# A change to a kernel

A Trainium2 kernel in Tile. Each change is traced through the code before it is run; then its result is given, and at the end why.

## The inputs

From the reference program:

~~~python
kernel_name = 'mk_prb_d1_jaxref_r4_4aa810'
~~~

The reference program's inputs, by name, type and shape:

~~~text
L0_attn_hidden_states: float32 [4, 1024, 512]
L0_attn_Wq: float32 [512, 2048]
L0_attn_bq: float32 [2048]
L0_attn_Wcmp: float32 [512, 1]
L0_attn_bcmp: float32 [1]
L0_attn_Wk: float32 [512, 128]
L0_attn_bk: float32 [128]
L0_attn_Wv: float32 [512, 128]
L0_attn_bv: float32 [128]
L0_attn_Wlk: float32 [512, 2048]
L0_attn_blk: float32 [2048]
L0_attn_Wlv: float32 [512, 2048]
L0_attn_blv: float32 [2048]
L0_attn_qn_w: float32 [128]
L0_attn_kn_w: float32 [128]
L0_attn_Wo: float32 [2048, 512]
L0_attn_bo: float32 [512]
L0_ffn_input2: float32 [512, 512]
L0_ffn_scale: float32 []
L0_ffn_scale1: float32 []
~~~

## The kernel

This version passes the check below. Parts that the changes do not touch are left out, as marked.

~~~python
import math
from contextlib import ExitStack
import numpy as np
import concourse.bass as bass
import concourse.tile as tile
from concourse import mybir
from concourse.bass import ds, ts
from concourse.masks import make_identity
from concourse._compat import with_exitstack
F32 = mybir.dt.float32
BF16 = mybir.dt.bfloat16
U32 = mybir.dt.uint32
AF = mybir.ActivationFunctionType
ALU = mybir.AluOpType
AX = mybir.AxisListType
P = 128
D = 128
RATIO = 4
ROPE = 64
HALF = ROPE // 2
BLK = 32
NB = P // BLK
EPS_LN = 1e-5
EPS_RMS = 1e-6
NEG = -1e30
TAKEN = 3e38
TAKEN_FROM = 1e38
# ... lines 28 to 56 left out
):
    nc = tc.nc
    B, S, HID = hidden.shape
    NH = Wq.shape[1] // D
    KK = HID // P
    NCH = S // P
    NU = NH // 2
    NE = P // RATIO
    NT = B * NCH
    NN = NT * NU
    assert S // RATIO <= 2 * P and NU == 8 and HID == 512
    const = ctx.enter_context(tc.tile_pool(name="const", bufs=1))
    work = ctx.enter_context(tc.tile_pool(name="work", bufs=2))
    dram = ctx.enter_context(tc.tile_pool(name="dram", bufs=2, space=bass.MemoryType.DRAM))
    psum = ctx.enter_context(tc.tile_pool(name="psum", bufs=2, space=bass.MemoryType.PSUM))
    def blocks(v):
        return v.rearrange("p (b i) -> p b i", i=BLK)
    def scratch(name, shape=(P, 512), dtype=F32):
        return work.tile(list(shape), dtype, tag="scratch", name=name, bufs=2)
    def pp(name):
        return psum.tile([P, 512], F32, tag="pp", name=name, bufs=2)
    ctx.enter_context(tc.manual_schedule())
    x_tiles, angles = {}, {}
    def load_x(t, purpose):
        b, c = divmod(t, NCH)
        xt = work.tile([P, HID], F32, tag="x", name=f"x_{purpose}_{t}")
        nc.sync.dma_start(xt, hidden[b, ts(c, P), :])
        x_tiles[purpose, t] = xt
    def load_angles(t):
        c = t % NCH
        cs = work.tile([P, ROPE], F32, tag="cs", name=f"cs_{t}")
        nc.sync.dma_start(cs, rope[ts(c, P), :])
        cse = work.tile([NE, ROPE], F32, tag="cse", name=f"cse_{t}")
        nc.sync.dma_start(
            cse, rope.rearrange("(n r) f -> n r f", r=RATIO)[ts(c, NE), RATIO - 1, :]
        )
        angles[t] = (cs, cse)
    wqk_sb = [const.tile([P, KK, 512], F32, name=f"wqk_{u}") for u in range(NU)]
    wlv_sb = [const.tile([P, KK, 256], F32, name=f"wlv_{u}") for u in range(NU)]
    wo_sb = [const.tile([P, 2, HID], F32, name=f"wo_{u}") for u in range(NU)]
    def load_wqk(u, engine):
        for i, w in enumerate((Wq, Wlk)):
            engine.dma_start(
                wqk_sb[u][:, :, ts(i, 256)], w[:, ts(u, 256)].rearrange("(k p) n -> p k n", p=P)
            )
    def load_wlv(u, engine):
        engine.dma_start(wlv_sb[u], Wlv[:, ts(u, 256)].rearrange("(k p) n -> p k n", p=P))
    def load_wo(u, engine):
        engine.dma_start(wo_sb[u], Wo[ts(u, 256), :].rearrange("(h p) n -> p h n", p=P))
    wkv_sb = const.tile([P, KK, 2 * D + 1], F32, name="wkv_sb")
    bias_f = work.tile([P, 1024], F32, tag="probT", name="bias_f", bufs=1)[0:BLK, 0:512]
    bkv_sb = const.tile([NE, 2 * D], F32, name="bkv_sb")
    norm_w = const.tile([P, 2, D], F32, name="norm_w")
    bcmp_sb = const.tile([P, 1], F32, name="bcmp_sb")
    scales = const.tile([P, 2], F32, name="scales")
    blv_n = work.tile([P, 2, P], F32, tag="cT", name="blv_n", bufs=1)[0:NH, 0, :]
    load_x(0, "norm")
    nc.vector.memset(bias_f, 0.0)
    nc.scalar.dma_start(bias_f[0:NU, 0:256], bq.rearrange("(u n) -> u n", u=NU))
    nc.scalar.dma_start(bias_f[0:NU, 256:512], blk.rearrange("(u n) -> u n", u=NU))
    load_wqk(0, nc.sync)
    with nc.allow_non_contiguous_dma(reason="512 words once"):
        nc.scalar.dma_start(
            wkv_sb[:, :, 2 * D : 2 * D + 1], Wcmp.rearrange("(k p) o -> p k o", p=P)
        )
    nc.sync.dma_start(wkv_sb[:, :, 0:D], Wk.rearrange("(k p) n -> p k n", p=P))
    nc.sync.dma_start(wkv_sb[:, :, D : 2 * D], Wv.rearrange("(k p) n -> p k n", p=P))
    nc.scalar.dma_start(norm_w[:, 0, :], qn_w.partition_broadcast(P))
    nc.scalar.dma_start(norm_w[:, 1, :], kn_w.partition_broadcast(P))
    nc.scalar.dma_start(bcmp_sb, bcmp.partition_broadcast(P))
    load_wqk(1, nc.sync)
    load_angles(0)
    nc.scalar.dma_start(bkv_sb[:, 0:D], bk.partition_broadcast(NE))
    nc.scalar.dma_start(bkv_sb[:, D : 2 * D], bv.partition_broadcast(NE))
    load_x(1, "norm")
    load_wqk(2, nc.sync)
    load_wlv(0, nc.sync)
    load_wlv(1, nc.sync)
    load_wlv(2, nc.sync)
    load_angles(1)
    def late_loads():
        nc.scalar.dma_start(blv_n, blv.rearrange("(h d) -> h d", h=NH))
        nc.scalar.dma_start(scales[:, 0:1], scale.partition_broadcast(P))
        nc.scalar.dma_start(scales[:, 1:2], scale1.partition_broadcast(P))
    bias_b = const.tile([P, 512], BF16, name="bias_b")
    nc.vector.memset(bias_b, 0.0)
    nhalf = const.tile([P, 4], F32, name="nhalf")
    nc.vector.memset(nhalf, -0.5)
    logits = const.tile([P, BLK], F32, name="logits")
    nc.vector.memset(logits, 0.0)
    picks = const.tile([P, NE], F32, name="picks")
    ident = const.tile([P, P], F32, name="ident")
    make_identity(nc, ident)
    inv = const.tile([P, 1], F32, name="inv")
    sel = const.tile([P, NU], BF16, name="sel")
    mask_b = const.tile([P, 2 * P + NE], BF16, name="mask_b")
    bo_sb = const.tile([P, HID], F32, name="bo_sb")
    blvT = const.tile([P, NH], F32, name="blvT")
    def small_constants():
        nc.vector.tensor_scalar(
            norm_w[:, 0, :], norm_w[:, 0, :], 1.0 / math.sqrt(D), None, ALU.mult
        )
        part = work.tile([P, 1024], F32, tag="probB", name="part", bufs=1).bitcast(BF16)
        part = part[0:BLK, 0:512]
        nc.vector.tensor_copy(bias_b[0:BLK, :], bias_f)
        nc.vector.tensor_tensor(bias_f, bias_f, bias_b[0:BLK, :], ALU.subtract)
        nc.vector.tensor_copy(part, bias_f)
        nc.vector.tensor_copy(bias_b[BLK : 2 * BLK, :], part)
        nc.vector.tensor_tensor(bias_f, bias_f, part, ALU.subtract)
        nc.vector.tensor_copy(bias_b[2 * BLK : 3 * BLK, :], bias_f)
        nc.vector.tensor_tensor(
            sel, ident[:, 0:NU], ident[:, BLK : BLK + NU], ALU.add
        )
        nc.vector.tensor_tensor(
            sel, sel, ident[:, 2 * BLK : 2 * BLK + NU], ALU.add
        )
    def pick_tokens():
        nc.gpsimd.memset(picks, 1.0)
        for base, step, mult in ((0, -RATIO, 1), (RATIO - 1, RATIO, -1)):
            nc.gpsimd.affine_select(
                out=picks,
                in_=picks,
                compare_op=ALU.is_ge,
                fill=0.0,
                base=base,
                pattern=[[step, NE]],
                channel_multiplier=mult,
            )
    def masks():
        mask_f = scratch("mask_f")
        nc.gpsimd.memset(mask_f[:, 0 : 2 * P + NE], 0.0)
        for cols, step, base, mult in (
            (ds(0, P), 1, 0, -1),
            (ds(P, P), -1, 0, 1),
            (ds(2 * P, NE), -RATIO, 1 - RATIO, 1),
        ):
            n = NE if step == -RATIO else P
            nc.gpsimd.affine_select(
                out=mask_f[:, cols],
                in_=mask_f[:, cols],
                compare_op=ALU.is_ge,
                fill=NEG,
                base=base,
                pattern=[[step, n]],
                channel_multiplier=mult,
            )
        nc.vector.tensor_copy(mask_b, mask_f[:, 0 : 2 * P + NE])
    def late_constants():
        nc.scalar.dma_start(bo_sb, bo.partition_broadcast(P))
        nc.vector.tensor_tensor(inv, scales[:, 0:1], scales[:, 1:2], ALU.mult)
        nc.vector.reciprocal(inv, inv)
        bp = pp("blvT_ps")
        nc.tensor.transpose(bp[:, 0:NH], blv_n, ident[:NH, :NH])
        nc.scalar.activation(blvT, bp[:, 0:NH], AF.Copy, scale=0.5)
    first_row = {}
    def load_first_row(u):
        row = work.tile([P, 1024], F32, tag="probB", name=f"first_row_{u}", bufs=1)[:, 0:512]
        for i, w in enumerate((Wq, Wlk)):
            nc.sync.dma_start(row[:, ts(i, 256)], w[0, ts(u, 256)].partition_broadcast(P))
        first_row[u] = row
    def fold_first_row(u):
        w = wqk_sb[u]
        nc.vector.tensor_tensor(
            w, w, first_row.pop(u).unsqueeze(1).to_broadcast([P, KK, 512]), ALU.subtract
        )
        for i, bias in enumerate((bq, blk)):
            nc.sync.dma_start(
                w[0:1, 0, ts(i, 256)], bias[ts(u, 256)].partition_broadcast(1)
            )
    def quantize(dst, src, scalar, tag, m=None):
        v = scratch(f"qv_{tag}") if tag[0] == "x" else src
        if m is None:
            m = scratch(f"qm_{tag}")
        nc.vector.tensor_scalar(v, src, scalar, None, ALU.mult)
        nc.vector.tensor_scalar(
            m.bitcast(U32), v.bitcast(U32), 0x7F800000, None, ALU.bitwise_and
        )
        nc.vector.tensor_scalar(m, m, FP8_MIN_NORMAL, 1.5 * 2.0**20, ALU.max, ALU.mult)
        nc.gpsimd.tensor_tensor(v, v, m, ALU.add)
        yield
        nc.gpsimd.tensor_tensor(v, v, m, ALU.subtract)
        yield
        nc.gpsimd.tensor_scalar(m, v, FP8_OVERFLOW, 0.0, ALU.mult, ALU.mult)
        yield
        nc.gpsimd.tensor_tensor(dst, v, m, ALU.add)
        yield
    w2_sb = const.tile([P, KK, HID], BF16, name="w2_sb")
    w2_raw = [wo_sb[NU // 2 + k][:, 0, :] for k in range(KK)]
    def round_w2():
        for k in range(KK):
            spare = wo_sb[NU // 2 + k][:, 1, :]
            yield from quantize(w2_sb[:, k, :], w2_raw[k], scales[:, 1:2], f"w2_{k}", spare)
    def rstd_of(ss, n, mul, eps, name):
        r = work.tile([P, 4], F32, tag="rstd", name=name, bufs=4)
        r = r[: ss.shape[0], 0:n]
        nc.gpsimd.tensor_scalar(r, ss, mul, eps, ALU.mult, ALU.add)
        nc.gpsimd.tensor_tensor(r, r, nhalf[: ss.shape[0], 0:n], ALU.pow)
        return r
    def square_sum(acc, src, name):
        junk = work.tile([P, D], BF16, tag="junk", name=f"junk_{name}", bufs=1)
        nc.scalar.activation(junk[: src.shape[0]], src, AF.Square, accum_out=acc)
    def rotate(th, cs, nh, a, name):
        p = th.shape[0]
        a = a.rearrange("p (h t f) -> p h t f", h=nh, t=2)
        bb = work.tile([p, nh, 2, HALF], F32, tag=f"ropeb{nh}", name=f"rb_{name}", bufs=1)
        x12 = th[:, :, 0:ROPE].rearrange("p h (t f) -> p h t f", t=2)
        def wide(v):
            return v.unsqueeze(1).unsqueeze(1).to_broadcast([p, nh, 2, HALF])
        nc.gpsimd.tensor_tensor(bb, x12, wide(cs[:, HALF:ROPE]), ALU.mult)
        yield
        nc.vector.tensor_tensor(a, x12, wide(cs[:, 0:HALF]), ALU.mult)
        yield
        nc.vector.tensor_tensor(x12[:, :, 0, :], a[:, :, 0, :], bb[:, :, 1, :], ALU.subtract)
        nc.vector.tensor_tensor(x12[:, :, 1, :], a[:, :, 1, :], bb[:, :, 0, :], ALU.add)
    entries = {}
    chunks = {}
    def chunk_prep(t):
        b, c = divmod(t, NCH)
        xt = x_tiles.pop(("norm", t))
        if c == 0:
            entries[b] = (
                work.tile([P, 2 * P], F32, tag="ckT", name=f"ckT_{b}"),
                work.tile([P, 2, D], F32, tag="cv", name=f"cv_{b}"),
            )
        ckT, cv = entries[b]
        st = work.tile([P, 8], F32, tag="lnst", name=f"lnst_{t}")
        nc.vector.bn_stats(st[:, 0:6], xt)
        nc.vector.bn_aggr(st[:, 6:8], st[:, 0:6])
        r = rstd_of(st[:, 7:8], 1, 1.0, EPS_LN, f"lnr_{t}")
        yield "A0"
        if c == 0:
            nc.gpsimd.memset(cv, 0.0)
        yield "B0"
        xn = None
        if t:
            off = work.tile([P, 2], F32, tag="off", name=f"off_{t}")
            nc.gpsimd.tensor_scalar(off[:, 0:1], st[:, 6:7], -1.0, None, ALU.mult)
            nc.scalar.activation(
                xt, xt, AF.Identity, bias=off[:, 0:1], scale=1.0, accum_out=off[:, 1:2]
            )
            nc.gpsimd.tensor_scalar(off[:, 1:2], off[:, 1:2], 1.0 / HID, None, ALU.mult)
        else:
            xn = scratch(f"xn_{t}")
            nc.vector.tensor_scalar(xn, xt, st[:, 6:7], r, ALU.subtract, ALU.mult)
        yield "A1"
        if t:
            xn = scratch(f"xn_{t}")
            nc.vector.tensor_scalar(xn, xt, off[:, 1:2], r, ALU.subtract, ALU.mult)
        yield "B1"
        xp = pp(f"xp_{t}")
        for k in range(KK):
            nc.tensor.transpose(xp[:, ts(k, P)], xn[:, ts(k, P)], ident)
        yield "A2"
        xnT = work.tile([P, KK + 1, P], F32, tag="xnT", name=f"xnT_{t}")
        nc.scalar.copy(xnT[:, 0:KK, :].rearrange("p k s -> p (k s)"), xp)
        if t:
            nc.scalar.copy(xnT[:, KK, :], xp[:, 0:P])
            nc.vector.memset(xnT[0:1, KK, :], 1.0)
        chunks[t] = xnT
        yield "B2"
        yp = pp(f"yp_{t}")
        for k in range(KK):
            nc.tensor.matmul(
                yp[:, 0 : 2 * D + 1],
                xnT[:, k, :],
                wkv_sb[:, k, :],
                start=(k == 0),
                stop=(k == KK - 1),
            )
        yield "A3"
        y = scratch(f"y_{t}")[:, 0 : 2 * D + 1]
        nc.scalar.copy(y[:, 0 : 2 * D], yp[:, 0 : 2 * D])
        nc.gpsimd.memset(y[:, 2 * D : 2 * D + 1], 1.0)
        nc.vector.tensor_scalar(
            logits[:, 0:1], yp[:, 2 * D : 2 * D + 1], bcmp_sb, None, ALU.add
        )
        row = work.tile([P, 2, BLK], F32, tag="row", name=f"row_{t}", bufs=1)
        red = work.tile([P, BLK // RATIO], F32, tag="red", name=f"red_{t}", bufs=1)
        nc.vector.transpose(row[:, 0, :], logits)
        fours = row[:, 0, :].rearrange("p (n r) -> p n r", r=RATIO)
        nc.vector.tensor_reduce(red, fours, AX.X, ALU.max)
        nc.vector.tensor_tensor(
            fours, fours, red.unsqueeze(2).to_broadcast([P, BLK // RATIO, RATIO]), ALU.subtract
        )
        nc.scalar.activation(row[:, 0, :], row[:, 0, :], AF.Exp)
        yield "B3"
        yield "A4"
        spread_w = work.tile([P, NE], F32, tag="spread", name=f"spread_{t}", bufs=1)
        nc.vector.transpose(row[:, 1, :], row[:, 0, :])
        nc.vector.tensor_scalar(spread_w, picks, row[:, 1, 0:1], None, ALU.mult)
        yield "B4"
        ep = pp(f"ep_{t}")
        nc.tensor.matmul(ep[0:NE, 0 : 2 * D + 1], spread_w, y, start=True, stop=True)
        yield "A5"
        total = work.tile([NE, 1], F32, tag="total", name=f"total_{t}", bufs=1)
        kv = work.tile([NE, 2, D], F32, tag="kv", name=f"kv_{t}", bufs=1)
        nc.vector.reciprocal(total, ep[0:NE, 2 * D : 2 * D + 1])
        nc.vector.scalar_tensor_tensor(
            kv.rearrange("p h d -> p (h d)"),
            ep[0:NE, 0 : 2 * D],
            total,
            bkv_sb,
            ALU.mult,
            ALU.add,
        )
        yield "B5"
        g, o = divmod(c * NE, P)
        nc.scalar.copy(cv[o : o + NE, g, :], kv[:, 1, :])
        ess = work.tile([NE, 1], F32, tag="ess", name=f"ess_{t}", bufs=1)
        square_sum(ess, kv[:, 0, :], f"e{t}")
        er = rstd_of(ess, 1, 1.0 / D, EPS_RMS, f"er_{t}")
        yield "A6"
        yield "B6"
        ck = kv[:, 0:1, :]
        nc.vector.scalar_tensor_tensor(
            ck[:, 0, :], ck[:, 0, :], er, norm_w[0:NE, 1, :], ALU.mult, ALU.mult
        )
        ra = work.tile([NE, ROPE], F32, tag="ra_e", name=f"ra_e{t}", bufs=1)
        rotation = rotate(ck, angles[t][1], 1, ra, f"e{t}")
        next(rotation)
        next(rotation)
        yield "A7"
        for _ in rotation:
            pass
        yield "B7"
        cp = pp(f"cp_{t}")
        nc.tensor.transpose(cp[:, 0:NE], ck[:, 0, :], ident[:NE, :NE])
        yield "A8"
        nc.scalar.copy(ckT[:, ts(c, NE)], cp[:, 0:NE])
        yield "B8"
    def chunk_eight(t):
        yield
        xt, xnT = x_tiles["sum", t], chunks[t]
        x8 = work.tile([P, KK * P], BF16, tag="x8", name=f"x8_{t}", bufs=1)
        src = xnT[:, 0:KK, :].rearrange("p k s -> p (k s)")
        yield from quantize(x8, src, scales[:, 0:1], f"x_{t}")
        yield
        fp = pp(f"fp_{t}")
        for k in range(KK):
            nc.tensor.matmul(
                fp, x8[:, ts(k, P)], w2_sb[:, k, :], start=(k == 0), stop=(k == KK - 1)
            )
        yield
        f = scratch(f"f_{t}")
        nc.vector.scalar_tensor_tensor(f, fp, inv, bo_sb, ALU.mult, ALU.add)
        nc.gpsimd.tensor_tensor(xt, xt, f, ALU.add)
    units = {}
    def place(n):
        return divmod(n, NU)
    def queries(n):
        t, u = place(n)
        xnT = chunks[t]
        qp = psum.tile([P, 512], F32, tag="qp", name=f"qp_{n}")
        for k in range(KK):
            nc.tensor.matmul(
                qp,
                xnT[:, k if k or not t else KK, :],
                wqk_sb[u][:, k, :],
                start=(k == 0),
                stop=(t > 0 and k == KK - 1),
            )
        if not t:
            nc.tensor.matmul(
                qp, sel[:, u : u + 1].to_broadcast([P, P]), bias_b, start=False, stop=True
            )
        ss = work.tile([P, 4], F32, tag="ss", name=f"ss_{n}")
        units[n] = {"qp": qp, "ss": ss}
    def squares(n, heads):
        w = units[n]
        for i in heads:
            square_sum(w["ss"][:, i : i + 1], w["qp"][:, ts(i, D)], f"{n}_{i}")
    def spread(n):
        w = units[n]
        w["r"] = rstd_of(w["ss"], 4, 1.0 / D, EPS_RMS, f"r_{n}")
    def normalize(n):
        w = units[n]
        qp, r = w.pop("qp"), w["r"]
        th = work.tile([P, 4, D], F32, tag="th", name=f"th_{n}", bufs=1)
        for i in range(4):
            nc.vector.scalar_tensor_tensor(
                th[:, i, :],
                qp[:, ts(i, D)],
                r[:, i : i + 1],
                norm_w[:, i // 2, :],
                ALU.mult,
                ALU.mult,
            )
        thb = work.tile([P, NB, 2, 2 * BLK], F32, tag="thb", name=f"thb_{n}", bufs=1)
        spare = thb.rearrange("p b t x -> p (b t x)")[:, 0 : 4 * ROPE]
        w["rotation"] = rotate(th, angles[place(n)[0]][0], 4, spare, f"{n}")
        next(w["rotation"])
        w["th"], w["thb"] = th, thb
    def go_on_rotating(n):
        next(units[n]["rotation"])
    def end_rotation(n):
        for _ in units[n].pop("rotation"):
            pass
    def by_dma(n):
        return NU <= n < NN - 1
    def turn_keys_here(n):
        w = units[n]
        th = w.pop("th")
        w.pop("thb")
        w["tq"] = tq = pp(f"tq_{n}")
        for i in range(4):
            nc.tensor.transpose(tq[:, ts(i, P)], th[:, i, :], ident)
    def keep_keys(n):
        w = units[n]
        tq = w.pop("tq").rearrange("p (t g a i) -> p t g a i", t=2, g=2, a=NB)
        qT, lkT = key_tiles(n)
        nc.scalar.copy(qT.rearrange("p a (i g) -> p g a i", g=2), tq[:, 0])
        nc.scalar.copy(lkT.rearrange("p a (g i) -> p g a i", g=2), tq[:, 1])
    def key_tiles(n):
        w = units[n]
        qT = work.tile([P, NB, 2 * BLK], F32, tag="qT", name=f"qT_{n}", bufs=3)
        lkT = work.tile([P, NB, 2 * BLK], F32, tag="lkT", name=f"lkT_{n}", bufs=NU + 3)
        w["qT"], w["lkT"] = qT.rearrange("p a (i g) -> p (a i) g", g=2), lkT
        return qT, lkT
    def turn_keys(n):
        w = units[n]
        th = w.pop("th").rearrange("p g (b i) -> p b g i", i=BLK)
        thb = w.pop("thb")
        nc.vector.transpose(
            thb[:, :, 0, :].rearrange("p b (i g) -> p b g i", g=2), th[:, :, 0:2, :]
        )
        nc.vector.transpose(
            thb[:, :, 1, :].rearrange("p b (g i) -> p b g i", g=2), th[:, :, 2:4, :]
        )
        turned = dram.tile([NB, NB, BLK, 4 * BLK], F32, tag="qk", name=f"qk_{n}")
        for a in range(NB):
            nc.sync.dma_start(
                turned[a].rearrange("b j x -> j b x"),
                thb[ds(a * BLK, BLK)].rearrange("p b t x -> p b (t x)"),
            )
        w["turned"] = turned
    def fetch_keys(n):
        w = units[n]
        turned = w.pop("turned").rearrange("a b j (t x) -> t (b j) a x", t=2)
        for tile_, of in zip(key_tiles(n), (0, 1)):
            nc.sync.dma_start(tile_, turned[of])
    def values_of(n):
        t, u = place(n)
        xnT = chunks[t]
        vp = pp(f"vp_{n}")
        for k in range(KK):
            nc.tensor.matmul(
                vp[:, 0:256],
                xnT[:, k, :],
                wlv_sb[u][:, k, :],
                start=(k == 0),
                stop=(k == KK - 1),
            )
        units[n]["vp"] = vp
    def keep_values(n):
        w = units[n]
        lv = work.tile([P, 2, D], F32, tag="lv", name=f"lv_{n}", bufs=NU + 2)
        nc.scalar.copy(lv.rearrange("p h d -> p (h d)"), w.pop("vp")[:, 0:256])
        w["lv"] = lv
    probs = [work.tile([P, 512], F32, name=f"prob_{h}", bufs=1) for h in range(2)]
    def columns(n):
        t, _ = place(n)
        c = t % NCH
        lo = 0 if c else P
        m = (c + 1) * NE
        return c, m, ds(lo, 2 * P - lo), ds(2 * P, m)
    def scores(n, h):
        t, _ = place(n)
        c, m, loc, spa = columns(n)
        w = units[n]
        qT, lkT = w["qT"], w["lkT"]
        ckT, _ = entries[t // NCH]
        if not h:
            w["sc"] = psum.tile([P, 2, 512], F32, tag="sc", name=f"sc_{n}", bufs=1)
# ... lines 530 to 543 left out
    def weigh(n):
# ... lines 545 to 547 left out
        top = work.tile([P, 2, 8], F32, tag="top", name=f"top_{n}")
        neg = [
            [
                work.tile([P, 1], F32, tag=f"neg_{h}_{part}", name=f"neg_{h}_{part}_{n}")
# ... lines 552 to 555 left out
        tot = work.tile([P, 2, 2], F32, tag="tot", name=f"tot_{n}")
        taken = work.tile([P, 2, 2 * P], BF16, tag="taken", name=f"taken_{n}", bufs=1)
# ... lines 558 to 594 left out
        w.update(tot=tot, taken=taken)
# ... lines 596 to 615 left out
    def settle_window(n):
        _, _, loc, _ = columns(n)
        tot = units[n].pop("tot")
        for h in range(2):
            nc.scalar.mul(probs[h][:, loc], probs[h][:, loc], tot[:, h, 0:1])
    def parts_of(n):
        c, m, _, _ = columns(n)
        return range(0 if c else 1, 3 if m <= P else 4)
    def of_heads(tile_, n):
        g = 2 * len(parts_of(n))
        return tile_[:, 0 : NB * g * BLK].rearrange("p (b g i) -> p b g i", g=g, i=BLK)
    def turn(n):
        parts = parts_of(n)
        g = len(parts)
        pb = work.tile([P, 1024], F32, tag="probB", name=f"probB_{n}", bufs=1)
        pb = of_heads(pb, n)
        for h in range(2):
            prob = probs[h]
            nc.vector.transpose(
                pb[:, :, ds(h * g, g), :],
                prob[:, parts[0] * P : (parts[-1] + 1) * P].rearrange(
                    "p (g b i) -> p b g i", b=NB, i=BLK
                ),
            )
        turned = dram.tile([P, 1024], F32, tag="pr", name=f"pr_{n}")
        turned = turned[:, 0 : NB * 2 * g * BLK]
        nc.sync.dma_start(turned, pb.rearrange("p b g i -> p (b g i)"))
        units[n]["pr"] = turned
# ... lines 644 to 656 left out
    def keep_turned(n):
        w, g = units[n], len(parts_of(n))
        probT = work.tile([P, 1024], F32, tag="probT", name=f"probT_{n}", bufs=1)
        probT = of_heads(probT, n)
        for h, tp in enumerate(w.pop("tp")):
            nc.scalar.copy(
                probT[:, :, ds(h * g, g), :],
                tp.rearrange("p (g a i) -> p a g i", a=NB, i=BLK),
            )
        w["probT"] = probT
    def fetch(n):
        probT = work.tile([P, 1024], F32, tag="probT", name=f"probT_{n}", bufs=1)
        probT = of_heads(probT, n)
        turned = units[n].pop("pr").rearrange("(a j) (b x) -> b j a x", a=NB, b=NB)
        for b in range(NB):
            nc.sync.dma_start(
                probT[ds(b * BLK, BLK)].rearrange("j a g i -> j a (g i)"), turned[b]
            )
        units[n]["probT"] = probT
    def values(n):
        t, _ = place(n)
        _, cv = entries[t // NCH]
        w, parts = units[n], parts_of(n)
        cp = psum.tile([P, 2, P], F32, tag="ctx", name=f"cp_{n}", bufs=1)
        probT = w.pop("probT")
        for h in range(2):
            for i in parts:
                if i < 2:
                    v = (w if i else units[n - NU])["lv"][:, h, :]
                else:
                    v = cv[:, i - 2, :]
                nc.tensor.matmul(
                    blocks(cp[:, h, :]),
                    v,
                    probT[:, :, h * len(parts) + i - parts[0], :],
                    start=(i == parts[0]),
                    stop=(i == parts[-1]),
                )
        w["cp"] = cp
    def keep_context(n):
        _, u = place(n)
        w = units[n]
        cT = work.tile([P, 2, P], F32, tag="cT", name=f"cT_{n}", bufs=1)
        cp = w.pop("cp")
# ... lines 701 to 710 left out
    def to_output(n):
        t, u = place(n)
        b, c = divmod(t, NCH)
        if u == 0:
            outs[t] = psum.tile([P, HID], F32, tag="out", name=f"op_{t}", bufs=1)
        op, cT = outs[t], units[n].pop("cT")
        for h in range(2):
            nc.tensor.matmul(
                op,
                cT[:, h, :],
                wo_sb[u][:, h, :],
                start=(u == 0 and h == 0),
                stop=(u == NU - 1 and h == 1),
            )
        if u == NU - 1:
            xt = x_tiles.pop(("sum", t))
            nc.vector.tensor_tensor(xt, xt, op, ALU.add)
            nc.sync.dma_start(out[b, ts(c, P), :], xt)
    running = []
    def steps(n=1):
        for g in running:
            for _ in range(n):
                next(g, None)
    def until(g, step):
        for at in g:
            if at == step:
                break
    def for_unit(n, *todo):
        if 0 <= n < NN:
            for f, *more in todo:
                f(n, *more)
    warm = pp("warm")
    for _ in range(12):
        nc.tensor.matmul(warm, bias_b[:, 0:P], bias_b, start=True, stop=True)
    first, rounding = chunk_prep(0), round_w2()
    until(first, "A1")
    until(first, "B2")
    small_constants()
    pick_tokens()
    masks()
    for s in range(-3, NN + 2):
        t, u = place(s)
        if s == -2 or u == 7 and 0 <= t and t + 2 < NT:
            running = [*running[-2:], chunk_prep(t + 2)]
        if u == 3 and 0 <= t < NT:
            load_x(t, "sum")
        if u == 5 and 0 <= t < NT:
            running = [*running[-2:], chunk_eight(t)]
        if u == 4 and 0 <= t and t + 2 < NT:
            load_x(t + 2, "norm")
# ... lines 761 to 766 left out
        if s < 0:
            until(first, ("B3", "B6", "B8")[s + 3])
# ... lines 769 to 772 left out
        if by_dma(s):
            turn(s)
        steps()
        for_unit(s + 3, (squares, (0, 1, 2, 3)), (spread,))
        for_unit(s - 2, (to_output,))
        steps()
        for_unit(s + 2, (end_rotation,))
        if s + 2 >= NU:
            for_unit(s + 2, (turn_keys,))
        for_unit(s + 1, (values_of,))
        if not by_dma(s):
            for_unit(s, (turn_here,))
        for_unit(s - 1, (values,))
        if by_dma(s):
            fetch(s)
        else:
            for_unit(s, (keep_turned,))
        if s + 2 >= NU:
            for_unit(s + 2, (fetch_keys,))
        for_unit(s + 1, (keep_values,))
# ... lines 793 to 796 left out
        if s < NU:
            if s == -2:
                late_loads()
            if s == -1:
                late_constants()
                for k in range(KK):
                    nc.scalar.dma_start(w2_raw[k], input2[ts(k, P), :])
            if 0 <= s < KK:
# ... lines 805 to 815 left out
_INS = [
# ... lines 817 to 821 left out
_OUTS = [((4, 1024, 512), "float32")]
def _constants(seq):
    freq = np.float32(1.0) / np.float32(10000.0) ** (
        np.arange(HALF, dtype=np.float32) * np.float32(2.0 / ROPE)
    )
    ang = np.arange(seq, dtype=np.float32)[:, None] * freq[None, :]
    rope = np.concatenate([np.cos(ang), np.sin(ang)], axis=1).astype(np.float32)
    r = np.arange(P) % 32
    rows = [(r // 3 == s) for s in range(3)] + [(r % 3 == k) for k in range(3)]
    return {"rope": rope, "rows": np.stack(rows, axis=1).astype(np.float32)}
def kernel(**inputs):
# ... lines 833 to 838 left out
    for name, a in given.items():
        arrays[f"in_{name}_dram"] = a
        args.append(
            nc.dram_tensor(
# ... lines 843 to 845 left out
    for i, (shape, dtype) in enumerate(_OUTS):
        dt = mybir.dt.from_np(np.dtype(dtype))
        args.append(nc.dram_tensor(f"out_{i}_dram", shape, dt, kind="ExternalOutput").ap())
# ... lines 849 to 853 left out
~~~

## The check

Each version is built for the chip and then run in the instruction-level simulator with its race detector on. The run must end, and the outputs must be finite and agree with the reference within bounds. A version can fail by a data race, a semaphore race, a deadlock, NaN or inf, wrong values, a read of memory that it has not written, or a refusal by the build. The simulator fills memory that was never written with NaN and refuses most reads of bytes that still belong to an earlier tile. Tile gives a tile its slot at its first write; tiles of one tag take their slots in the order in which the code first writes them, while other ready work may be reordered; a deadlock over slots is found when the kernel is built.

## Change 1, to the kernel above

~~~diff
--- before.py
+++ after.py
@@ -77,20 +77,19 @@
         return psum.tile([P, 512], F32, tag="pp", name=name, bufs=2)
     ctx.enter_context(tc.manual_schedule())
     x_tiles, angles = {}, {}
-    def load_x(t, purpose):
+    def load_x(t, purpose, extra=False):
         b, c = divmod(t, NCH)
-        xt = work.tile([P, HID], F32, tag="x", name=f"x_{purpose}_{t}")
+        if extra:
+            xt = scratch(f"x_{purpose}_{t}")
+        else:
+            xt = work.tile([P, HID], F32, tag="x", name=f"x_{purpose}_{t}")
         nc.sync.dma_start(xt, hidden[b, ts(c, P), :])
         x_tiles[purpose, t] = xt
     def load_angles(t):
         c = t % NCH
         cs = work.tile([P, ROPE], F32, tag="cs", name=f"cs_{t}")
         nc.sync.dma_start(cs, rope[ts(c, P), :])
-        cse = work.tile([NE, ROPE], F32, tag="cse", name=f"cse_{t}")
-        nc.sync.dma_start(
-            cse, rope.rearrange("(n r) f -> n r f", r=RATIO)[ts(c, NE), RATIO - 1, :]
-        )
-        angles[t] = (cs, cse)
+        angles[t] = cs
     wqk_sb = [const.tile([P, KK, 512], F32, name=f"wqk_{u}") for u in range(NU)]
     wlv_sb = [const.tile([P, KK, 256], F32, name=f"wlv_{u}") for u in range(NU)]
     wo_sb = [const.tile([P, 2, HID], F32, name=f"wo_{u}") for u in range(NU)]
@@ -103,9 +102,10 @@
         engine.dma_start(wlv_sb[u], Wlv[:, ts(u, 256)].rearrange("(k p) n -> p k n", p=P))
     def load_wo(u, engine):
         engine.dma_start(wo_sb[u], Wo[ts(u, 256), :].rearrange("(h p) n -> p h n", p=P))
-    wkv_sb = const.tile([P, KK, 2 * D + 1], F32, name="wkv_sb")
+    wkv_sb = const.tile([P, KK, 2 * D], F32, name="wkv_sb")
+    wcmp_sb = const.tile([P, HID], F32, name="wcmp_sb")
     bias_f = work.tile([P, 1024], F32, tag="probT", name="bias_f", bufs=1)[0:BLK, 0:512]
-    bkv_sb = const.tile([NE, 2 * D], F32, name="bkv_sb")
+    bkv_sb = const.tile([P, 2 * D], F32, name="bkv_sb")
     norm_w = const.tile([P, 2, D], F32, name="norm_w")
     bcmp_sb = const.tile([P, 1], F32, name="bcmp_sb")
     scales = const.tile([P, 2], F32, name="scales")
@@ -115,10 +115,7 @@
     nc.scalar.dma_start(bias_f[0:NU, 0:256], bq.rearrange("(u n) -> u n", u=NU))
     nc.scalar.dma_start(bias_f[0:NU, 256:512], blk.rearrange("(u n) -> u n", u=NU))
     load_wqk(0, nc.sync)
-    with nc.allow_non_contiguous_dma(reason="512 words once"):
-        nc.scalar.dma_start(
-            wkv_sb[:, :, 2 * D : 2 * D + 1], Wcmp.rearrange("(k p) o -> p k o", p=P)
-        )
+    nc.scalar.dma_start(wcmp_sb, Wcmp.rearrange("f o -> (f o)").partition_broadcast(P))
     nc.sync.dma_start(wkv_sb[:, :, 0:D], Wk.rearrange("(k p) n -> p k n", p=P))
     nc.sync.dma_start(wkv_sb[:, :, D : 2 * D], Wv.rearrange("(k p) n -> p k n", p=P))
     nc.scalar.dma_start(norm_w[:, 0, :], qn_w.partition_broadcast(P))
@@ -126,8 +123,8 @@
     nc.scalar.dma_start(bcmp_sb, bcmp.partition_broadcast(P))
     load_wqk(1, nc.sync)
     load_angles(0)
-    nc.scalar.dma_start(bkv_sb[:, 0:D], bk.partition_broadcast(NE))
-    nc.scalar.dma_start(bkv_sb[:, D : 2 * D], bv.partition_broadcast(NE))
+    nc.scalar.dma_start(bkv_sb[:, 0:D], bk.partition_broadcast(P))
+    nc.scalar.dma_start(bkv_sb[:, D : 2 * D], bv.partition_broadcast(P))
     load_x(1, "norm")
     load_wqk(2, nc.sync)
     load_wlv(0, nc.sync)
@@ -142,9 +139,8 @@
     nc.vector.memset(bias_b, 0.0)
     nhalf = const.tile([P, 4], F32, name="nhalf")
     nc.vector.memset(nhalf, -0.5)
-    logits = const.tile([P, BLK], F32, name="logits")
-    nc.vector.memset(logits, 0.0)
-    picks = const.tile([P, NE], F32, name="picks")
+    ones = const.tile([P, BLK], F32, name="ones")
+    nc.vector.memset(ones, 1.0)
     ident = const.tile([P, P], F32, name="ident")
     make_identity(nc, ident)
     inv = const.tile([P, 1], F32, name="inv")
@@ -170,18 +166,6 @@
         nc.vector.tensor_tensor(
             sel, sel, ident[:, 2 * BLK : 2 * BLK + NU], ALU.add
         )
-    def pick_tokens():
-        nc.gpsimd.memset(picks, 1.0)
-        for base, step, mult in ((0, -RATIO, 1), (RATIO - 1, RATIO, -1)):
-            nc.gpsimd.affine_select(
-                out=picks,
-                in_=picks,
-                compare_op=ALU.is_ge,
-                fill=0.0,
-                base=base,
-                pattern=[[step, NE]],
-                channel_multiplier=mult,
-            )
     def masks():
         mask_f = scratch("mask_f")
         nc.gpsimd.memset(mask_f[:, 0 : 2 * P + NE], 0.0)
@@ -268,26 +252,19 @@
         yield
         nc.vector.tensor_tensor(x12[:, :, 0, :], a[:, :, 0, :], bb[:, :, 1, :], ALU.subtract)
         nc.vector.tensor_tensor(x12[:, :, 1, :], a[:, :, 1, :], bb[:, :, 0, :], ALU.add)
+    GC = P // NE
     entries = {}
     chunks = {}
+    tokens = {}
+    pooled = {}
     def chunk_prep(t):
-        b, c = divmod(t, NCH)
         xt = x_tiles.pop(("norm", t))
-        if c == 0:
-            entries[b] = (
-                work.tile([P, 2 * P], F32, tag="ckT", name=f"ckT_{b}"),
-                work.tile([P, 2, D], F32, tag="cv", name=f"cv_{b}"),
-            )
-        ckT, cv = entries[b]
         st = work.tile([P, 8], F32, tag="lnst", name=f"lnst_{t}")
         nc.vector.bn_stats(st[:, 0:6], xt)
         nc.vector.bn_aggr(st[:, 6:8], st[:, 0:6])
         r = rstd_of(st[:, 7:8], 1, 1.0, EPS_LN, f"lnr_{t}")
         yield "A0"
-        if c == 0:
-            nc.gpsimd.memset(cv, 0.0)
         yield "B0"
-        xn = None
         if t:
             off = work.tile([P, 2], F32, tag="off", name=f"off_{t}")
             nc.gpsimd.tensor_scalar(off[:, 0:1], st[:, 6:7], -1.0, None, ALU.mult)
@@ -295,122 +272,167 @@
                 xt, xt, AF.Identity, bias=off[:, 0:1], scale=1.0, accum_out=off[:, 1:2]
             )
             nc.gpsimd.tensor_scalar(off[:, 1:2], off[:, 1:2], 1.0 / HID, None, ALU.mult)
+            mean = off[:, 1:2]
         else:
-            xn = scratch(f"xn_{t}")
-            nc.vector.tensor_scalar(xn, xt, st[:, 6:7], r, ALU.subtract, ALU.mult)
+            mean = st[:, 6:7]
         yield "A1"
-        if t:
-            xn = scratch(f"xn_{t}")
-            nc.vector.tensor_scalar(xn, xt, off[:, 1:2], r, ALU.subtract, ALU.mult)
+        nc.vector.tensor_scalar(xt, xt, mean, r, ALU.subtract, ALU.mult)
         yield "B1"
-        xp = pp(f"xp_{t}")
+        if not t:
+            turn_tokens_here(xt)
+            yield "T"
+        xb = scratch(f"xb_{t}")
+        log = work.tile([P, 1], F32, tag="log", name=f"log_{t}", bufs=1)
+        row = work.tile([P, 2, BLK], F32, tag="row", name=f"row_{t}", bufs=1)
+        red = work.tile([P, BLK // RATIO], F32, tag="red", name=f"red_{t}", bufs=1)
+        nc.vector.scalar_tensor_tensor(
+            xb, xt, 1.0, wcmp_sb, ALU.mult, ALU.mult, accum_out=log
+        )
+        nc.vector.tensor_scalar(row[:, 0, :], ones, log, bcmp_sb, ALU.mult, ALU.add)
+        nc.vector.transpose(row[:, 1, :], row[:, 0, :])
+        fours = row[:, 1, :].rearrange("p (n r) -> p n r", r=RATIO)
+        def wide(v):
+            return v.unsqueeze(2).to_broadcast([P, BLK // RATIO, RATIO])
+        nc.vector.tensor_reduce(red, fours, AX.X, ALU.max)
+        nc.vector.tensor_tensor(fours, fours, wide(red), ALU.subtract)
+        nc.scalar.activation(row[:, 1, :], row[:, 1, :], AF.Exp)
+        yield "A2"
+        nc.vector.transpose(
+            xb.rearrange("p (b j k) -> p b k j", b=NB, k=KK),
+            xt.rearrange("p (k b i) -> p b k i", b=NB, k=KK),
+        )
+        tokens[t] = dram.tile([P, HID], F32, tag="xb", name=f"xb_dram_{t}", bufs=GC + 2)
+        nc.sync.dma_start(tokens[t], xb)
+        yield "B2"
+        nc.vector.tensor_reduce(red, fours, AX.X, ALU.add)
+        nc.vector.reciprocal(red, red)
+        nc.vector.tensor_tensor(fours, fours, wide(red), ALU.mult)
+        nc.vector.tensor_tensor(
+            xt.rearrange("p (b j k) -> p b j k", b=NB, k=KK),
+            xb.rearrange("p (b j k) -> p b j k", b=NB, k=KK),
+            row[:, 1:2, :].unsqueeze(3).to_broadcast([P, NB, BLK, KK]),
+            ALU.mult,
+        )
+        yield "A3"
+        few = work.tile([P, P], F32, tag="few", name=f"few_{t}", bufs=1)
+        nc.vector.tensor_reduce(
+            few.rearrange("p (n k) -> p n k", k=KK),
+            xt.rearrange("p (n r k) -> p n k r", r=RATIO, k=KK),
+            AX.X,
+            ALU.add,
+        )
+        g, i = divmod(t, GC)
+        if g not in pooled:
+            pooled[g] = dram.tile([GC, P, P], F32, tag="pooled", name=f"pooled_{g}")
+        nc.sync.dma_start(pooled[g][i], few)
+        yield "B3"
+    def turn_tokens_here(xt):
+        xp = pp("xp")
         for k in range(KK):
-            nc.tensor.transpose(xp[:, ts(k, P)], xn[:, ts(k, P)], ident)
-        yield "A2"
-        xnT = work.tile([P, KK + 1, P], F32, tag="xnT", name=f"xnT_{t}")
-        nc.scalar.copy(xnT[:, 0:KK, :].rearrange("p k s -> p (k s)"), xp)
-        if t:
-            nc.scalar.copy(xnT[:, KK, :], xp[:, 0:P])
-            nc.vector.memset(xnT[0:1, KK, :], 1.0)
-        chunks[t] = xnT
-        yield "B2"
-        yp = pp(f"yp_{t}")
+            nc.tensor.transpose(xp[:, ts(k, P)], xt[:, ts(k, P)], ident)
+        xnT = work.tile([P, P, KK], F32, tag="xnT", name="xnT_0")
+        nc.scalar.copy(
+            xnT.rearrange("p s k -> p k s"), xp.rearrange("p (k s) -> p k s", k=KK)
+        )
+        chunks[0] = (xnT, None)
+    def fetch_tokens(t):
+        xnT = work.tile([P, P, KK], F32, tag="xnT", name=f"xnT_{t}")
+        turned = tokens.pop(t).rearrange("(a i) (b x) -> b i a x", a=NB, b=NB)
+        for b in range(NB):
+            nc.sync.dma_start(
+                xnT[ds(b * BLK, BLK)].rearrange("i (a j) k -> i a (j k)", a=NB), turned[b]
+            )
+        chunks[t] = (xnT, work.tile([P, P], F32, tag="xone", name=f"xone_{t}"))
+    def put_ones(t):
+        xnT, xone = chunks[t]
+        nc.scalar.copy(xone, xnT[:, :, 0])
+        nc.gpsimd.memset(xone[0:1], 1.0)
+    def chunk_entries(g, n):
+        b, half = divmod(g, NCH // GC)
+        if b not in entries:
+            entries[b] = (
+                work.tile([P, 2 * P], F32, tag="ckT", name=f"ckT_{b}"),
+                [work.tile([P, D], F32, tag=f"cv_{i}", name=f"cv_{i}_{b}") for i in range(2)],
+            )
+        ckT, cv = entries[b]
+        few = scratch(f"fewT_{g}_{n}").rearrange("p (n k) -> p n k", k=KK)
+        if n < GC:
+            nc.gpsimd.memset(few, 0.0)
+        turned = pooled[g].rearrange("c (a i) (b x) -> b i (c a) x", a=NB, b=NB)
+        for i in range(NB):
+            nc.sync.dma_start(
+                few[ds(i * BLK, BLK), 0 : n * NE].rearrange("i (a e) k -> i a (e k)", e=NE // NB),
+                turned[i][:, 0 : n * NB],
+            )
+        cse = work.tile([P, ROPE], F32, tag="cse", name=f"cse_{g}_{n}", bufs=1)
+        nc.sync.dma_start(
+            cse, rope.rearrange("(n r) f -> n r f", r=RATIO)[ts(half, P), RATIO - 1, :]
+        )
+        yield "A4"
+        yield "B4"
+        ep = pp(f"ep_{g}_{n}")
         for k in range(KK):
             nc.tensor.matmul(
-                yp[:, 0 : 2 * D + 1],
-                xnT[:, k, :],
+                ep[:, 0 : 2 * D],
+                few[:, :, k],
                 wkv_sb[:, k, :],
                 start=(k == 0),
                 stop=(k == KK - 1),
             )
-        yield "A3"
-        y = scratch(f"y_{t}")[:, 0 : 2 * D + 1]
-        nc.scalar.copy(y[:, 0 : 2 * D], yp[:, 0 : 2 * D])
-        nc.gpsimd.memset(y[:, 2 * D : 2 * D + 1], 1.0)
-        nc.vector.tensor_scalar(
-            logits[:, 0:1], yp[:, 2 * D : 2 * D + 1], bcmp_sb, None, ALU.add
-        )
-        row = work.tile([P, 2, BLK], F32, tag="row", name=f"row_{t}", bufs=1)
-        red = work.tile([P, BLK // RATIO], F32, tag="red", name=f"red_{t}", bufs=1)
-        nc.vector.transpose(row[:, 0, :], logits)
-        fours = row[:, 0, :].rearrange("p (n r) -> p n r", r=RATIO)
-        nc.vector.tensor_reduce(red, fours, AX.X, ALU.max)
+        yield "A5"
+        kv = work.tile([P, 2, D], F32, tag="kv", name=f"kv_{g}_{n}", bufs=1)
         nc.vector.tensor_tensor(
-            fours, fours, red.unsqueeze(2).to_broadcast([P, BLK // RATIO, RATIO]), ALU.subtract
-        )
-        nc.scalar.activation(row[:, 0, :], row[:, 0, :], AF.Exp)
-        yield "B3"
-        yield "A4"
-        spread_w = work.tile([P, NE], F32, tag="spread", name=f"spread_{t}", bufs=1)
-        nc.vector.transpose(row[:, 1, :], row[:, 0, :])
-        nc.vector.tensor_scalar(spread_w, picks, row[:, 1, 0:1], None, ALU.mult)
-        yield "B4"
-        ep = pp(f"ep_{t}")
-        nc.tensor.matmul(ep[0:NE, 0 : 2 * D + 1], spread_w, y, start=True, stop=True)
-        yield "A5"
-        total = work.tile([NE, 1], F32, tag="total", name=f"total_{t}", bufs=1)
-        kv = work.tile([NE, 2, D], F32, tag="kv", name=f"kv_{t}", bufs=1)
-        nc.vector.reciprocal(total, ep[0:NE, 2 * D : 2 * D + 1])
-        nc.vector.scalar_tensor_tensor(
-            kv.rearrange("p h d -> p (h d)"),
-            ep[0:NE, 0 : 2 * D],
-            total,
-            bkv_sb,
-            ALU.mult,
-            ALU.add,
-        )
+            kv.rearrange("p h d -> p (h d)"), ep[:, 0 : 2 * D], bkv_sb, ALU.add
+        )
+        nc.scalar.copy(cv[half], kv[:, 1, :])
+        ess = work.tile([P, 1], F32, tag="ess", name=f"ess_{g}_{n}", bufs=1)
+        square_sum(ess, kv[:, 0, :], f"e{g}_{n}")
+        er = rstd_of(ess, 1, 1.0 / D, EPS_RMS, f"er_{g}_{n}")
         yield "B5"
-        g, o = divmod(c * NE, P)
-        nc.scalar.copy(cv[o : o + NE, g, :], kv[:, 1, :])
-        ess = work.tile([NE, 1], F32, tag="ess", name=f"ess_{t}", bufs=1)
-        square_sum(ess, kv[:, 0, :], f"e{t}")
-        er = rstd_of(ess, 1, 1.0 / D, EPS_RMS, f"er_{t}")
-        yield "A6"
-        yield "B6"
         ck = kv[:, 0:1, :]
         nc.vector.scalar_tensor_tensor(
-            ck[:, 0, :], ck[:, 0, :], er, norm_w[0:NE, 1, :], ALU.mult, ALU.mult
-        )
-        ra = work.tile([NE, ROPE], F32, tag="ra_e", name=f"ra_e{t}", bufs=1)
-        rotation = rotate(ck, angles[t][1], 1, ra, f"e{t}")
+            ck[:, 0, :], ck[:, 0, :], er, norm_w[:, 1, :], ALU.mult, ALU.mult
+        )
+        ra = work.tile([P, ROPE], F32, tag="ra_e", name=f"ra_e{g}_{n}", bufs=1)
+        rotation = rotate(ck, cse, 1, ra, f"e{g}_{n}")
         next(rotation)
         next(rotation)
-        yield "A7"
+        yield "A6"
         for _ in rotation:
             pass
+        yield "B6"
+        cp = pp(f"cp_{g}_{n}")
+        nc.tensor.transpose(cp[:, 0:P], ck[:, 0, :], ident)
+        yield "A7"
+        nc.scalar.copy(ckT[:, ts(half, P)], cp[:, 0:P])
         yield "B7"
-        cp = pp(f"cp_{t}")
-        nc.tensor.transpose(cp[:, 0:NE], ck[:, 0, :], ident[:NE, :NE])
-        yield "A8"
-        nc.scalar.copy(ckT[:, ts(c, NE)], cp[:, 0:NE])
-        yield "B8"
     def chunk_eight(t):
         yield
-        xt, xnT = x_tiles["sum", t], chunks[t]
+        xt, xnT = x_tiles["sum", t], chunks[t][0]
         x8 = work.tile([P, KK * P], BF16, tag="x8", name=f"x8_{t}", bufs=1)
-        src = xnT[:, 0:KK, :].rearrange("p k s -> p (k s)")
+        src = xnT.rearrange("p s k -> p (s k)")
         yield from quantize(x8, src, scales[:, 0:1], f"x_{t}")
+        nc.gpsimd.tensor_tensor(xt, xt, bo_sb, ALU.add)
         yield
+        x8 = x8.rearrange("p (s k) -> p s k", k=KK)
         fp = pp(f"fp_{t}")
         for k in range(KK):
             nc.tensor.matmul(
-                fp, x8[:, ts(k, P)], w2_sb[:, k, :], start=(k == 0), stop=(k == KK - 1)
+                fp, x8[:, :, k], w2_sb[:, k, :], start=(k == 0), stop=(k == KK - 1)
             )
         yield
-        f = scratch(f"f_{t}")
-        nc.vector.scalar_tensor_tensor(f, fp, inv, bo_sb, ALU.mult, ALU.add)
-        nc.gpsimd.tensor_tensor(xt, xt, f, ALU.add)
+        nc.vector.scalar_tensor_tensor(xt, fp, inv, xt, ALU.mult, ALU.add)
     units = {}
     def place(n):
         return divmod(n, NU)
     def queries(n):
         t, u = place(n)
-        xnT = chunks[t]
+        xnT, xone = chunks[t]
         qp = psum.tile([P, 512], F32, tag="qp", name=f"qp_{n}")
         for k in range(KK):
             nc.tensor.matmul(
                 qp,
-                xnT[:, k if k or not t else KK, :],
+                xnT[:, :, k] if k or not t else xone,
                 wqk_sb[u][:, k, :],
                 start=(k == 0),
                 stop=(t > 0 and k == KK - 1),
@@ -443,7 +465,7 @@
             )
         thb = work.tile([P, NB, 2, 2 * BLK], F32, tag="thb", name=f"thb_{n}", bufs=1)
         spare = thb.rearrange("p b t x -> p (b t x)")[:, 0 : 4 * ROPE]
-        w["rotation"] = rotate(th, angles[place(n)[0]][0], 4, spare, f"{n}")
+        w["rotation"] = rotate(th, angles[place(n)[0]], 4, spare, f"{n}")
         next(w["rotation"])
         w["th"], w["thb"] = th, thb
     def go_on_rotating(n):
@@ -468,8 +490,8 @@
         nc.scalar.copy(lkT.rearrange("p a (g i) -> p g a i", g=2), tq[:, 1])
     def key_tiles(n):
         w = units[n]
-        qT = work.tile([P, NB, 2 * BLK], F32, tag="qT", name=f"qT_{n}", bufs=3)
-        lkT = work.tile([P, NB, 2 * BLK], F32, tag="lkT", name=f"lkT_{n}", bufs=NU + 3)
+        qT = work.tile([P, NB, 2 * BLK], F32, tag="qT", name=f"qT_{n}", bufs=2)
+        lkT = work.tile([P, NB, 2 * BLK], F32, tag="lkT", name=f"lkT_{n}", bufs=NU + 2)
         w["qT"], w["lkT"] = qT.rearrange("p a (i g) -> p (a i) g", g=2), lkT
         return qT, lkT
     def turn_keys(n):
@@ -496,12 +518,12 @@
             nc.sync.dma_start(tile_, turned[of])
     def values_of(n):
         t, u = place(n)
-        xnT = chunks[t]
+        xnT = chunks[t][0]
         vp = pp(f"vp_{n}")
         for k in range(KK):
             nc.tensor.matmul(
                 vp[:, 0:256],
-                xnT[:, k, :],
+                xnT[:, :, k],
                 wlv_sb[u][:, k, :],
                 start=(k == 0),
                 stop=(k == KK - 1),
@@ -684,7 +706,7 @@
                 if i < 2:
                     v = (w if i else units[n - NU])["lv"][:, h, :]
                 else:
-                    v = cv[:, i - 2, :]
+                    v = cv[i - 2]
                 nc.tensor.matmul(
                     blocks(cp[:, h, :]),
                     v,
@@ -727,10 +749,10 @@
             nc.vector.tensor_tensor(xt, xt, op, ALU.add)
             nc.sync.dma_start(out[b, ts(c, P), :], xt)
     running = []
-    def steps(n=1):
-        for g in running:
-            for _ in range(n):
-                next(g, None)
+    def steps():
+        for g in list(running):
+            if next(g, running) is running:
+                running.remove(g)
     def until(g, step):
         for at in g:
             if at == step:
@@ -742,22 +764,27 @@
     warm = pp("warm")
     for _ in range(12):
         nc.tensor.matmul(warm, bias_b[:, 0:P], bias_b, start=True, stop=True)
+    ready = {-1: [0], 0: [1], 1: [2, 3], 2: [4, 5], 3: [6, 7]}
+    ready.update({t: [t + GC] for t in range(GC, NT - GC)})
+    made = {0: (0, 2), 1: (0, GC), 3: (1, GC)}
+    made.update({t: ((t + 1) // GC, GC) for t in range(2 * GC - 1, NT - 1, GC)})
     first, rounding = chunk_prep(0), round_w2()
-    until(first, "A1")
-    until(first, "B2")
+    until(first, "T")
     small_constants()
-    pick_tokens()
     masks()
+    start = chunk_entries(0, 1)
     for s in range(-3, NN + 2):
         t, u = place(s)
-        if s == -2 or u == 7 and 0 <= t and t + 2 < NT:
-            running = [*running[-2:], chunk_prep(t + 2)]
+        if u == 7 and t + 1 in ready:
+            running.append(chunk_prep(ready[t + 1][0]))
         if u == 3 and 0 <= t < NT:
             load_x(t, "sum")
+        if u == 4 and t in made:
+            running.append(chunk_entries(*made[t]))
         if u == 5 and 0 <= t < NT:
-            running = [*running[-2:], chunk_eight(t)]
-        if u == 4 and 0 <= t and t + 2 < NT:
-            load_x(t + 2, "norm")
+            running.append(chunk_eight(t))
+        if u == 4 and 0 <= t and t + 1 in ready:
+            load_x(ready[t + 1][0], "norm")
         for_unit(s, (scores, 0), (scores, 1))
         for_unit(s - 2, (keep_context,))
         if s < NU - 1:
@@ -765,7 +792,11 @@
         for_unit(s, (weigh,))
         for_unit(s + 3, (queries,))
         if s < 0:
-            until(first, ("B3", "B6", "B8")[s + 3])
+            if s == -3:
+                until(first, "B3")
+                next(start)
+            else:
+                until(start, ("A5", "B7")[s + 2])
         for_unit(s + 2, (normalize,))
         for_unit(s, (settle,))
         for_unit(s, (settle_window,))
@@ -773,9 +804,19 @@
         if by_dma(s):
             turn(s)
         steps()
+        if len(ready.get(t, ())) == 2 and u == 0:
+            extra = chunk_prep(ready[t][1])
+            next(extra)
         for_unit(s + 3, (squares, (0, 1, 2, 3)), (spread,))
         for_unit(s - 2, (to_output,))
         steps()
+        if len(ready.get(t, ())) == 2 and u == 0:
+            until(extra, "A1")
+        if len(ready.get(t, ())) == 2 and u == 1:
+            for _ in extra:
+                pass
+        if u == 3 and 0 <= t < NT - 1:
+            put_ones(t + 1)
         for_unit(s + 2, (end_rotation,))
         if s + 2 >= NU:
             for_unit(s + 2, (turn_keys,))
@@ -789,6 +830,10 @@
             for_unit(s, (keep_turned,))
         if s + 2 >= NU:
             for_unit(s + 2, (fetch_keys,))
+        if u == 2 and 0 <= t < NT - 1:
+            fetch_tokens(t + 1)
+        if u == 7 and len(ready.get(t + 1, ())) == 2:
+            load_x(ready[t + 1][1], "norm", True)
         for_unit(s + 1, (keep_values,))
         if 0 <= s < NU:
             fold_first_row(s)
~~~

### Trace

1. Hunks, in order.
   - `load_x` gains `extra`, which takes the tile from tag "scratch" (bufs=2). `angles[t]` is now `cs` alone.
   - `wkv_sb` loses a column. `wcmp_sb` [128,512] is new, and `bkv_sb` spans 128 partitions.
   - The Wcmp load becomes a partition broadcast, and the bk/bv broadcasts widen from NE to P partitions. `ones` replaces `logits`; `picks` and `pick_tokens` go.
   - `chunk_prep` is rewritten: tags "scratch", "log", "row", "red", "few", and DRAM tags "xb" (bufs=6) and "pooled" (bufs=2).
   - New functions: `turn_tokens_here`, `fetch_tokens`, `put_ones`, `chunk_entries`. `cv` becomes two tiles.
   - `chunk_eight`, `queries` and `values_of` index xnT as [P, s, k]. `qT` goes to 2 slots, `lkT` to 10.
   - `steps` now drops finished generators. The main loop gets `ready`, `made`, `start` and `extra`.

2. Constants: NCH=8, NT=32, NU=8, NN=256, NE=32, GC=4. `ready` is -1:[0], 0:[1], 1:[2,3], 2:[4,5], 3:[6,7], then t:[t+4] for 4..27. That covers chunks 0 to 31 once each. `made` has 0:(0,2), 1:(0,4), 3:(1,4), 7:(2,4), ..., 27:(7,4), so all eight groups appear.

3. Does the token layout survive the DRAM trip? The block transpose puts x[a*32+j, k*128+b*32+i] at partition a*32+i, column b*128+j*4+k. `fetch_tokens` reads "(a i) (b x) -> b i a x" into partition b*32+i, s=a*32+j. xnT[p,s,k] is therefore feature k*128+p of token s, the row that `wkv_sb[:, k, :]` holds. The mapping is right.

4. Does pooling index correctly? `row[:,0,:]` holds the logit across 32 columns, and its transpose gives logit[a*32+j] at column j on the block's partitions. Groups of four are normalized and the product is reduced over r, giving few[a*32+i, b*32+e*4+k]. `chunk_entries` sends this to partition b*32+i, column c*32+a*8+e, component k. Merging (c a) is legal: 4 strides of 4096 equal 16384. For n<4 the memset covers the remainder.

5. Are later entries harmful in `values`? Their rows of `cv` are now nonzero (at least the bias), so probabilities past m must be zero. The earlier version already prepared the next chunk's rows while the current chunk was being read. The zeroing lines lie in left-out code (scores, settle, weigh), so no fault is shown here.

6. Start-up. `first` runs to "T", then to "B3" at s=-3, which stores `pooled[0][0]`. `start` fetches it and reaches "B7" at s=-1, before scores(0). Prep of chunk 1 starts at s=-1 and stores tokens[1] at s=1; `fetch_tokens(1)` comes at s=2 and `put_ones` at s=3, before queries(8) at s=5. That closes.

7. Key slots. At the end of trip s, tiles for s+1 and s+2 are live in `qT`: two. `lkT` needs s+1-8 through s+2: ten. Both counts fit, given that scores(s) stands earlier in the trip.

8. Tag "scratch" before the first extra chunk. At s=4 `chunk_entries(0,2)` takes one slot, freed by its matmuls on the first `steps()` of s=5. `chunk_eight(0)` takes two on the second `steps()` of s=5; their last use is the final add of `quantize`, on the first `steps()` of s=7. At the end of s=7, `load_x(ready[t + 1][1], "norm", True)` puts x_norm_3 in one slot.

9. Chunk 2 is appended at s=7 and gets one `next` per `steps()`. At s=7 it reaches A0 and B0; at s=8, A1 and B1; at s=9, A2 and B2. In the A2 segment it allocates and writes xb_2 (scratch), row_2 and red_2. By line numbers at most one unseen line, 772, stands between `settle_window` and `if by_dma(s)`. The printed run from there to the `extra` blocks has exactly two `steps()`. Line 772 is the natural place for the otherwise uncalled `go_on_rotating`.

10. What remains of chunk 2 after B2? `nc.vector.tensor_reduce(red, fours, AX.X, ALU.add)` reads row_2, and the following `tensor_tensor` reads xb_2 and row_2. These are emitted on the first `steps()` of s=10.

11. At s=9, after the second `steps()`, u==1 and `ready[1]` has two members, so `for _ in extra: pass` runs chunk 3 from A1 to its end. Its stt writes xb_3 with `xb = scratch(...)`. The two scratch slots hold x_norm_3, which that instruction reads, and xb_2, which has its reader later in the code. No slot is free.

12. Is "scratch" the only shortage? `row` is `tag="row", ..., bufs=1`. row_3 is written by `nc.vector.tensor_scalar(row[:, 0, :], ones, log, bcmp_sb, ...)` while row_2 still has its s=10 readers; `red` with bufs=1 is alike. Writer and missing readers are all VectorE instructions. If VectorE's instructions keep code order, a wait at xb_3 or row_3 also blocks the reads that would release the slots.

13. Could reordering rescue it? If the builder moved chunk 2's s=10 reads ahead of chunk 3's writes, slots would come free. `ctx.enter_context(tc.manual_schedule())` points to code order being kept, though its body is not printed. In code order the cycle is closed: the xb_3 write waits for xb_2's release, which waits for a VectorE read queued behind it.

14. Remaining places. The "x" tag holds at two: x_norm_1 ends at s=2, and x_sum_0 ends at s=9, before x_sum_1 at s=11. `pooled_0` is last read at t=1, long before `pooled_2` is written. At most four "xb" tiles in DRAM await their fetch at once. The matmul operand `xnT[:, :, k]` steps four elements along its row, which is legal in SBUF. SBUF growth is roughly cancelled: +2048 for wcmp and +512 for few, against -2048 for the key tiles and several small removals. The accumulate output of `scalar_tensor_tensor` must be a sum; the printed lines do not settle that.

15. Weighing. Layouts and the `ready`/`made` tables hold. The fault is at t=1, u=1, where the rest of chunk 3's preparation after A1 is emitted between B2 and the following segment of chunk 2, with one "row" slot and both "scratch" slots held. With code order kept it is certain and found at the build. The forecast is a slot deadlock; the doubt lies in how freely the builder reorders.

Verdict before the run: it deadlocks (chance of passing: 14 in 100).

### Result

The version deadlocked.

~~~text
DeadlockException: Deadlock detected!
Tile xb_3_1527 (needed by I-1531, InstTensorScalarPtr from kernel.py::288) is waiting for a slot of tag 'scratch' of pool 'work' (bufs=2); all of that tag's slots are held by x_norm_3_1311, xb_2_1498.
If the tiles on a line above must be live at the same time, raise bufs= for their tag or give some of them another tag.
  line 894, in kernel: with tile.TileContext(nc) as tc:
~~~

## Trying a fix

Steps 9 to 11 found this: `xb_3_1527` waits on "scratch" with bufs=2, held by `x_norm_3_1311` and `xb_2_1498`. Step 12 adds `row` and `red`. Delaying chunk 3 past chunk 2's s=10 reads releases every tag; raising one `bufs` would not.

~~~diff
--- before.py
+++ after.py
@@ -813,5 +813,5 @@
         if len(ready.get(t, ())) == 2 and u == 0:
             until(extra, "A1")
-        if len(ready.get(t, ())) == 2 and u == 1:
+        if len(ready.get(t, ())) == 2 and u == 2:
             for _ in extra:
                 pass
~~~

At u == 2 both `steps()` precede chunk 3's tail, so A3 and B3 end chunk 2's use of `xb_2`, `row_2`, `red_2` and `few_2`. `lnr_3` then lives beside r_11 to r_13, filling exactly four "rstd" slots. Chunk 3's pooled store still precedes the group's entries at s=12, and the same holds for chunks 5 and 7. The remaining doubts are the accumulated sum of `scalar_tensor_tensor`, SBUF space and left-out lines. Chance of passing: 77 in 100.

The patched version passed the check.

The run confirms the new order at all three extra chunks; it was not run on a chip. It cures the fault and keeps the whole change, but each extra chunk ends one trip later. "releases every tag" is false: `x_norm_3` keeps one "scratch" slot until chunk 3's own tail. "filling exactly four" is false too: `normalize` last reads r_11 at s=9 and r_12 before `spread(13)`, leaving `lnr_3` and r_13 live.

## Why change 1 failed

The deciding rule is that a tile waits until a slot of its tag is released, that a release needs the holder's last reader, and that under `tc.manual_schedule()` a reader later in the same engine's code cannot pass the wait; the wait and the holders are in the message. Before the change, "norm" tiles had the tag "x", and `chunk_prep` for t + 2 was started once per chunk. After the start-up trips the printed code runs no second `chunk_prep` to its end in one go between its segments. Both protections went with this change.

On a chip. The build stops while the instructions are being ordered, so no program exists and nothing reaches a chip.

The trace in hindsight. The forecast was right. Steps 8 to 11 decided it. Recounted: chunk 2 is at "B0" after s=7, "B1" after s=8, "B2" after s=9 and "B3" after s=10; `lkT` needs ten slots and `qT` two.

Step 5 rested on left-out lines, step 9 on a guess about line 772, and step 13 on the unprinted body of `manual_schedule`. The first result settles that no reordering rescued the cycle. The pass shows that the accumulated sum doubted in step 14 keeps the outputs within bounds.

The second shortage in step 12, row_3 against row_2 with bufs=1, is not in the message. It comes later in the same code. The patched version does not have it, so no run tested it alone.

To carry over. When two generators of the same kind are interleaved, count the live tiles of every tag that they share, whoever else uses it, at each point where one of them takes a tile. Include tiles whose last reader lies in a segment the other has not yet emitted.
